# A change to a kernel

A Trainium2 kernel in raw Bass. Each change is traced through the code before it is run; then its result is given, and at the end why.

## The inputs

From the reference program:

~~~python
kernel_name = 'mk_cond_resid_d2_seqx_r8_51c48e'
~~~

The reference program's inputs, by name, type and shape:

~~~text
x: float32 [128, 32, 512]
itok_B_78_3631: int32 [128]
itok_B_6_15: int32 [128]
L0_cond_log_dt: float32 [32]
L0_cond_C: float32 [32, 64, 2]
L0_cond_log_A_real: float32 [32, 64]
L0_cond_A_imag: float32 [32, 64]
L0_cond_D: float32 [32]
L1_cond_base_weight: float32 [512, 512]
L1_cond_base_bias: float32 [512]
L1_cond_lora_A_w: float32 [32, 16, 512]
L1_cond_lora_B_w: float32 [32, 512, 16]
~~~

## The kernel

This version passes the check below. Lines that stand in the diff are not repeated here, as marked.

~~~python
import math
from contextlib import ExitStack
import concourse.bass as bass
from concourse import mybir
F32 = mybir.dt.float32
F32R = mybir.dt.float32r
I32 = mybir.dt.int32
ALU = mybir.AluOpType
ACT = mybir.ActivationFunctionType
P = 128
NB, NH, L = 128, 32, 512
NS = 64
LC = L // P
AD, R = 32, 16
NA, NC = 16, 32
BT = P // NH
NT = NB // BT
BR = BT * R
PAD = P + L
# ... lines 20 to 32 stand in the diff
            return ctx.enter_context(nc.sbuf_tensor(name, shape, dt))
        def pb(name, shape):
            return ctx.enter_context(nc.psum_tensor(name, shape, F32))
        def sem(name):
# ... lines 37 to 70 stand in the diff
        eye = sb("eye", [P, P])
        a_raw = sb("a_raw", [P, AD, LC * R])
# ... lines 73 to 95 stand in the diff
        xt_landed = [sem(f"xt_landed{s}") for s in range(TS)]
# ... lines 97 to 137 stand in the diff
                    sp.dma_start(b_raw[R * q:R * (q + 1), s, :],
                                 b_rows[bass.ds(i * R, R), :]).then_inc(b_landed[s], 16)
            def load_x_tile(t, s):
                sp.dma_start(x_t[:, s, :], x_tile[t]).then_inc(xt_landed[s], 16)
            def store(t, s):
                sp.wait_ge(o_done, t + 1)
# ... lines 144 to 149 stand in the diff
                sp.wait_ge(xlo_done, t + (1 - TS))
                load_x_tile(t, t % TS)
            with sp.Fori(1, NT // BS) as lap:
                for s in range(BS):
                    t = lap * BS + s
                    sp.wait_ge(bhi_done, t + (1 - BS))
                    sp.wait_ge(blo_done, t + (1 - BS))
                    load_b(t, s)
                    sp.wait_ge(xlo_done, t + (1 - TS))
                    load_x_tile(t, s % TS)
                    store(t - BS, s)
            for s in range(OS):
                store(NT - OS + s, s)
            for s in range(OS):
                sp.wait_ge(stored[s], 16 * (NT // OS))
        @block.gpsimd
        def _(pool):
            steps = [0]
            def link(ins):
# ... lines 169 to 201 stand in the diff
            pool.wait_ge(w_hi_done, 1)
            pool.wait_ge(w_eye, LC)
# ... lines 204 to 217 stand in the diff
            with pool.Fori(1, NT // TS) as lap:
                for s in range(TS):
                    pool.wait_ge(h_done, lap * TS + (s + 1 - TS))
                    gather(lap * TS + s, s)
# ... lines 222 to 257 stand in the diff
                    act.wait_ge(base_done, t + (1 - TS))
                act.activation(x_hi[:, s % TS, :, :].rearrange("p c n -> p (c n)"), x_t[:, s % TS, :],
                               ACT.Copy).then_inc(xhi_done, 1)
            def tile_b(t, s, lap, first):
                act.wait_ge(b_landed[s % BS], 16 * BT * (lap + 1))
# ... lines 263 to 273 stand in the diff
                tile_in(t, t, t < TS)
                tile_h(t - 1, t - 1, t - 1 < TS)
                tile_b(t, t, 0, t < TS)
            with act.Fori(1, NT // BS) as lap:
                for s in range(BS):
                    t = lap * BS + s
                    tile_in(t, s, False)
                    tile_h(t - 1, s + BS - 1, False)
                    tile_b(t, s, lap, False)
            tile_h(NT - 1, BS - 1, False)
        @block.vector
        def _(dve):
            steps = [0]
            def link(ins):
                steps[0] += 1
# ... lines 289 to 387 stand in the diff
                V.tensor_tensor(xt, xt, z_all[:, :, bass.ds(t * BT, BT), :].rearrange("p c b h -> p c (b h)"),
                                ALU.add).then_inc(x1_done, 1)
            def tile_in(t, s, first):
                dve.wait_ge(xhi_done, t + 1)
                if not first:
                    dve.wait_ge(base_done, t + (1 - TS))
                V.tensor_tensor(x_lo[:, s % TS, :, :].rearrange("p c n -> p (c n)"), x_t[:, s % TS, :],
                                x_hi[:, s % TS, :, :].rearrange("p c n -> p (c n)").bitcast(F32),
                                ALU.subtract).then_inc(xlo_done, 1)
            def tile_b(t, s, first):
                dve.wait_ge(bhi_done, t + 1)
                if not first:
                    dve.wait_ge(y_done, t + (1 - TS))
                V.tensor_tensor(b_hl[BR:P, s % TS, :], b_raw[:, s % BS, :],
# ... lines 402 to 410 stand in the diff
                                h_hi[0:BR, s % TS, :].bitcast(F32), ALU.subtract).then_inc(hlo_done, 1)
            def tile_out(t, s, lap, first):
                dve.wait_ge(y_done, t + 1)
                if not first:
# ... lines 415 to 421 stand in the diff
                last = isinstance(t, int) and t >= NT
                if not isinstance(t, int) or t >= 2:
                    tile_out(t - 2, s - 2, lap if s >= 2 else lap - 1, out_free)
                if not last:
                    tile_x1(t, s, lap * (OS // TS) + s // TS)
                    tile_in(t, s, free)
                if not isinstance(t, int) or 1 <= t <= NT:
                    tile_h(t - 1, s - 1, isinstance(t, int) and t - 1 < TS)
                if not last:
                    tile_b(t, s, free)
            for s in range(OS):
                step(s, s, 0, s < TS, True)
            for s in range(2):
                step(OS + s, s, 1, False, True)
            for s in range(2, OS):
                step(OS + s, s, 1, False, False)
            with dve.Fori(2, NT // OS) as lap:
                for s in range(OS):
                    step(lap * OS + s, s, lap, False, False)
            for s in range(2):
# ... lines 442 to 476 stand in the diff
                    pe.wait_ge(o_done, t + (1 - TS))
                terms = [(c, x, w) for c in range(LC) for x, w in ((x_hi, w_hi), (x_hi, w_lo), (x_lo, w_hi))]
                for n, (c, x, w) in enumerate(terms):
                    last = nc.tensor.matmul(y_ps[:, s, :], x[:, s, c, :], w[:, c, :], start=(n == 0), stop=False)
# ... lines 481 to 491 stand in the diff
                tile(t, t, True)
            with pe.Fori(1, NT // TS) as lap:
                for s in range(TS):
                    tile(lap * TS + s, s, False)
def kernel(**inputs):
    import numpy as np
    import concourse.bacc as bacc
    from concourse.bass_utils import run_bass_kernel_spmd
    g = {k: np.asarray(v) for k, v in inputs.items()}
    def both(a):
        return np.concatenate([a.T, a.T], axis=0)
# ... lines 503 to 519 stand in the diff
        "bias": g["L1_cond_base_bias"].reshape(1, L),
        "a_t": g["L1_cond_lora_A_w"].reshape(AD, R, LC, P).transpose(3, 0, 2, 1).reshape(P, AD, LC * R),
        "b_rows": g["L1_cond_lora_B_w"].transpose(0, 2, 1).reshape(AD * R, L),
    }
    arrays = {k: np.ascontiguousarray(v) for k, v in arrays.items()}
    nc = bacc.Bacc("TRN2", target_bir_lowering=False, num_devices=1)
    args = [nc.dram_tensor(k, a.shape, mybir.dt.from_np(a.dtype), kind="ExternalInput").ap()
            for k, a in arrays.items()]
    args.append(nc.dram_tensor("out", (NB * NH, L), F32, kind="ExternalOutput").ap())
    build(nc, *args)
    r = run_bass_kernel_spmd(nc, [arrays], core_ids=[0])
    return r.results[0]["out"].reshape(NB, NH, L)
~~~

## The check

Each version is built for the chip and then run in the instruction-level simulator with its race detector on. The run must end, and the outputs must be finite and agree with the reference within bounds. A version can fail by a data race, a semaphore race, a deadlock, NaN or inf, wrong values, a read of memory that it has not written, or a refusal by the build. The simulator fills memory that was never written with NaN and refuses most reads of bytes that still belong to an earlier tile.

## Change 1, to the kernel above

~~~diff
--- before.py
+++ after.py
@@ -20,13 +20,23 @@
 assert NA * NC == L and 2 * NS == P
 TWO_PI_HI = 6.28125
 TWO_PI_LO = 2 * math.pi - TWO_PI_HI
+PI = 3.1415925
 ROUND = 1.5 * 2.0 ** 23
+G = 8
+NG = NH // G
+NF = 2 * NA + NC
+LOG2_E = 1 / math.log(2)
+LN2_HI = 0.693359375
+LN2_LO = math.log(2) - LN2_HI
 XS = 4
-ZS = 2
+CS = 2
+ZS = 4
+KS = 2
 TS = 2
-BS = 4
-OS = 4
-def build(nc, x_conv, x_tile, params, phases, d_row, length, ids_row, w_t, bias, a_t, b_rows, out):
+BS = XS
+OS = XS
+assert TS == CS
+def build(nc, x_conv, x_tile, params, table, d_row, length, ids_row, w_t, bias, a_t, b_rows, out):
     ctx = ExitStack()
     with ctx:
         def sb(name, shape, dt=F32):
@@ -37,34 +47,39 @@
             return ctx.enter_context(nc.semaphore(name))
         k_pad = nc.dram_tensor("k_pad", (NH, PAD), F32, kind="Internal").ap()
         par = sb("par", [P, 5, NH])
-        ph = sb("ph", [P, 3, 4])
+        tab = sb("tab", [P, 3, NF])
         dt = sb("dt", [P, NH])
         ea = sb("ea", [P, NH])
         zr = sb("zr", [P, NH])
         zi = sb("zi", [P, NH])
-        sm = sb("sm", [P, 16, NH])
-        li = sb("li", [P, NA + NC], I32)
-        lf = sb("lf", [P, NA + NC])
-        TA, TC = NH * NA, NH * NC
-        gg = sb("gg", [P, NH, NA])
-        g2 = sb("g2", [P, NH, NA])
-        ee = sb("ee", [P, NH, NC])
-        k_sb = sb("k_sb", [NA, NH, NC])
-        d_at = sb("d_at", [NA, NH])
+        ez = sb("ez", [P, NH])
+        ex = sb("ex", [P, 4, NH])
+        ex_i = sb("ex_i", [P, NH], I32)
+        an = sb("an", [P, 2, 2, NH])
+        cs = sb("cs", [P, 2, NH])
+        sm = sb("sm", [P, 10, NH])
+        mag = sb("mag", [P, NH, NA + NC])
+        ang = sb("ang", [P, G, NF])
+        trn = sb("trn", [P, G, NF])
+        red = sb("red", [P, G, NF])
+        sines = sb("sines", [P, G, NF])
+        gg = sb("gg", [P, KS, G, NA])
+        g2 = sb("g2", [P, G, NA])
+        ee = sb("ee", [P, KS, G, NC])
+        k_sb = sb("k_sb", [NA, KS, G * NC])
+        d_sb = sb("d_sb", [1, NH * NC])
+        row0 = sb("row0", [1, NA])
         zero = sb("zero", [NH, P])
         pos = sb("pos", [P, LC, NB], I32)
         len_sb = sb("len_sb", [P, NB], I32)
         mask = sb("mask", [P, LC, NB])
         x_in = sb("x_in", [P, XS, L])
         strip = sb("strip", [P, XS, L])
+        xc_hi = sb("xc_hi", [P, CS, L], F32R)
+        xc_lo = sb("xc_lo", [P, CS, L], F32R)
+        s_hi = sb("s_hi", [P, CS, L], F32R)
+        s_lo = sb("s_lo", [P, CS, L], F32R)
         z_all = sb("z_all", [P, LC, NB, NH])
-        scratch = z_all[:, :, :, :].rearrange("p c b h -> p (c b h)")
-        mag = scratch[:, 0:TA + TC].rearrange("p (h a) -> p h a", h=NH)
-        ang = scratch[:, TA + TC:2 * (TA + TC)]
-        o = 2 * (TA + TC)
-        red = scratch[:, o:o + 2 * TA + TC]
-        o += 2 * TA + TC
-        trn = scratch[:, o:o + 2 * TA + TC]
         w_sb = sb("w_sb", [P, LC, L])
         w_hi = sb("w_hi", [P, LC, L], F32R)
         w_lo = sb("w_lo", [P, LC, L], F32R)
@@ -73,23 +88,25 @@
         a_hl = sb("a_hl", [P, AD, 2, LC * R], F32R)
         ids = sb("ids", [1, NB], I32)
         id_f = sb("id_f", [1, 2, NB])
-        ag = sb("ag", [P, TS, 2, LC, 2, BT, R], F32R)
-        own = sb("own", [P, BT, NH])
+        ag = sb("ag", [P, TS, LC, 2, BT, R], F32R)
+        own = sb("own", [BR, BT, NH])
         bias_sb = sb("bias_sb", [P, L])
         x_t = sb("x_t", [P, TS, L])
-        x_hi = sb("x_hi", [P, TS, LC, P], F32R)
-        x_lo = sb("x_lo", [P, TS, LC, P], F32R)
-        b_raw = sb("b_raw", [BR, BS, L])
+        x_hi = xc_hi[:, :, :].rearrange("p s (c n) -> p s c n", c=LC)
+        x_lo = xc_lo[:, :, :].rearrange("p s (c n) -> p s c n", c=LC)
+        b_raw = x_in[0:BR, :, :]
+        o_sb = strip
         b_hl = sb("b_hl", [P, TS, L], F32R)
-        h_m = sb("h_m", [P, TS, P])
+        h_b = sb("h_b", [BR, TS, P])
+        h_s = sb("h_s", [BR, TS, P])
+        h_m = sb("h_m", [BR, TS, P])
         h_hi = sb("h_hi", [P, TS, P], F32R)
         h_lo = sb("h_lo", [BR, TS, P], F32R)
-        o_sb = sb("o_sb", [P, OS, L])
-        k_ps = pb("k_ps", [P, 2, L])
+        k_ps = pb("k_ps", [P, KS, L])
         z_ps = pb("z_ps", [P, ZS, L])
         y_ps = pb("y_ps", [P, TS, L])
-        h_ps = pb("h_ps", [P, TS, L])
-        par_in, phase_in, d_in, len_in, ids_in = (sem(n) for n in ("par_in", "phase_in", "d_in", "len_in", "ids_in"))
+        h_ps = z_ps
+        par_in, table_in, d_in, len_in, ids_in = (sem(n) for n in ("par_in", "table_in", "d_in", "len_in", "ids_in"))
         w_in, a_in, bias_in = sem("w_in"), sem("a_in"), sem("bias_in")
         x_landed = [sem(f"x_landed{s}") for s in range(XS)]
         strip_landed = [sem(f"strip_landed{s}") for s in range(XS)]
@@ -97,41 +114,58 @@
         b_landed = [sem(f"b_landed{s}") for s in range(BS)]
         stored = [sem(f"stored{s}") for s in range(OS)]
         k_stored, pad_stored = sem("k_stored"), sem("pad_stored")
-        pool_step, dve_step, act_step = sem("pool_step"), sem("dve_step"), sem("act_step")
-        counters, exps0, z_ready = sem("counters"), sem("exps0"), sem("z_ready")
-        mags, exps1, reduced, sines = sem("mags"), sem("exps1"), sem("reduced"), sem("sines")
-        turn_ready = sem("turn_ready")
-        factors, k_done, k_ready, zeroed = sem("factors"), sem("k_done"), sem("k_ready"), sem("zeroed")
-        mask_ready, conv_done, x1_done = sem("mask_ready"), sem("conv_done"), sem("x1_done")
-        z_masked = sem("z_masked")
+        pool_step, dve_step = sem("pool_step"), sem("dve_step")
+        pos_ready, zeroed, ea_ready, zr_ready, ez_ready = (
+            sem(n) for n in ("pos_ready", "zeroed", "ea_ready", "zr_ready", "ez_ready"))
+        den_ready, exponents, mags, angle_ready, cs_ready, ct_ready = (
+            sem(n) for n in ("den_ready", "exponents", "mags", "angle_ready", "cs_ready", "ct_ready"))
+        reduced, sines_ready, factors, k_done, k_copied = (
+            sem(n) for n in ("reduced", "sines_ready", "factors", "k_done", "k_copied"))
+        conv_done, z_masked = sem("conv_done"), sem("z_masked")
+        x1_done = sem("x1_done")
+        xc_hi_done, xc_lo_done, s_hi_done, s_lo_done = (
+            sem(n) for n in ("xc_hi_done", "xc_lo_done", "s_hi_done", "s_lo_done"))
         w_eye, w_hi_done, w_split = sem("w_eye"), sem("w_hi_done"), sem("w_split")
         a_hi_done, a_split, ids_ready, own_ready = sem("a_hi_done"), sem("a_split"), sem("ids_ready"), sem("own_ready")
         gathered = sem("gathered")
         xhi_done, xlo_done, bhi_done, blo_done = sem("xhi_done"), sem("xlo_done"), sem("bhi_done"), sem("blo_done")
-        h_done, hm_done, hhi_done, hlo_done = sem("h_done"), sem("hm_done"), sem("hhi_done"), sem("hlo_done")
+        h_done, hb_done, hs_done, hm_done, hhi_done, hlo_done = (
+            sem(n) for n in ("h_done", "hb_done", "hs_done", "hm_done", "hhi_done", "hlo_done"))
         base_done, y_done, o_done = sem("base_done"), sem("y_done"), sem("o_done")
         block = ctx.enter_context(nc.Block())
         @block.sync
         def _(sp):
             sp.dma_start(par[:, :, :], params).then_inc(par_in, 16)
-            sp.dma_start(ph[:, :, :], phases).then_inc(phase_in, 16)
+            sp.dma_start(tab[:, :, :], table).then_inc(table_in, 16)
+            sp.dma_start(d_sb[:, :], d_row).then_inc(d_in, 16)
             sp.dma_start(ids[:, :], ids_row).then_inc(ids_in, 16)
-            sp.wait_ge(zeroed, 2)
-            sp.dma_start(d_at[0:1, :], d_row).then_inc(d_in, 16)
+            sp.wait_ge(zeroed, 1)
             sp.dma_start(k_pad[:, 0:P], zero[:, :]).then_inc(pad_stored, 16)
             sp.dma_start(len_sb[:, :], length.to_broadcast((P, NB))).then_inc(len_in, 16)
             def load_x(h, s):
                 sp.dma_start(x_in[:, s, :], x_conv[h]).then_inc(x_landed[s], 16)
+            def load_strip(h, s):
+                row = k_pad[bass.ds(h, 1), 1:1 + L]
+                src = bass.AP(tensor=row.tensor, offset=row.offset, ap=[[1, P], [1, L]])
+                sp.dma_start(strip[:, s, :], src).then_inc(strip_landed[s], 16)
             for s in range(XS):
                 load_x(s, s)
+            sp.dma_start(a_raw[:, :, :], a_t).then_inc(a_in, 16)
             sp.dma_start(w_sb[:, :, :], w_t).then_inc(w_in, 16)
-            sp.dma_start(a_raw[:, :, :], a_t).then_inc(a_in, 16)
             sp.dma_start(bias_sb[:, :], bias.to_broadcast((P, L))).then_inc(bias_in, 16)
+            sp.wait_ge(pad_stored, 16)
+            sp.wait_ge(k_stored, 16)
+            for s in range(XS):
+                load_strip(s, s)
             with sp.Fori(1, NH // XS) as lap:
+                sp.wait_ge(k_stored, lap * 8 + 16)
                 for s in range(XS):
-                    sp.wait_ge(conv_done, lap * XS + (s + 1 - XS))
-                    load_x(lap * XS + s, s)
-            sp.wait_ge(ids_ready, 4)
+                    h = lap * XS + s
+                    sp.wait_ge(xc_lo_done, h + (1 - XS))
+                    load_x(h, s)
+                    sp.wait_ge(s_lo_done, h + (1 - XS))
+                    load_strip(h, s)
+            sp.wait_ge(ids_ready, 1)
             def load_b(t, s):
                 for q in range(BT):
                     i = sp.value_load(ids[0:1, bass.ds(t * BT + q, 1)], min_val=0, max_val=AD - 1)
@@ -144,6 +178,7 @@
                 sp.dma_start(out[bass.ds(t * P, P), :], o_sb[:, s, :]).then_inc(stored[s], 16)
             for t in range(TS):
                 load_x_tile(t, t)
+            sp.wait_ge(xc_lo_done, NH)
             for t in range(BS):
                 load_b(t, t)
             for t in range(TS, BS):
@@ -169,33 +204,64 @@
                 steps[0] += 1
                 ins.then_inc(pool_step, 1)
                 pool.wait_ge(pool_step, steps[0])
-            nc.gpsimd.iota(li[:, 0:NA], pattern=[[NC, NA]], base=0, channel_multiplier=0)
-            nc.gpsimd.iota(li[:, NA:NA + NC], pattern=[[1, NC]], base=0,
-                           channel_multiplier=0).then_inc(counters, 1)
-            nc.gpsimd.memset(d_at[:, :], 0.0).then_inc(zeroed, 1)
-            nc.gpsimd.memset(zero[:, :], 0.0).then_inc(zeroed, 1)
-            pool.wait_ge(turn_ready, 1)
-            pool.wait_ge(z_ready, 1)
-            nc.gpsimd.tensor_tensor(mag[:, :, :], zr[:, :].unsqueeze(2).to_broadcast((P, NH, NA + NC)),
-                                    lf[:, :].unsqueeze(1).to_broadcast((P, NH, NA + NC)),
-                                    ALU.mult).then_inc(mags, 1)
-            nc.gpsimd.iota(pos[:, :, :], pattern=[[P, LC], [0, NB]], base=0,
-                           channel_multiplier=1).then_inc(counters, 1)
-            link(nc.gpsimd.memset(eye[:, :], 0.0))
-            link(nc.gpsimd.affine_select(out=eye[:, :], in_=eye[:, :], compare_op=ALU.not_equal, fill=1.0,
-                                         base=0, pattern=[[-1, P]], channel_multiplier=1))
-            link(nc.gpsimd.memset(own[:, :, :], 1.0))
-            for o in (0, BR):
-                half = own[o:o + BR, :, :]
-                link(nc.gpsimd.affine_select(out=half, in_=half, compare_op=ALU.is_ge, fill=0.0, base=0,
-                                             pattern=[[-R, BT], [0, NH]], channel_multiplier=1))
-                nc.gpsimd.affine_select(out=half, in_=half, compare_op=ALU.is_ge, fill=0.0, base=R - 1,
-                                        pattern=[[R, BT], [0, NH]], channel_multiplier=-1).then_inc(own_ready, 1)
-                pool.wait_ge(own_ready, 1 + o // BR)
+            g = nc.gpsimd
+            link(g.memset(zero[:, :], 0.0))
+            g.memset(row0[:, :], 0.0).then_inc(zeroed, 1)
+            pool.wait_ge(zeroed, 1)
+            g.memset(row0[:, 0:1], 1.0).then_inc(zeroed, 1)
+            g.iota(pos[:, :, :], pattern=[[P, LC], [0, NB]], base=0, channel_multiplier=1).then_inc(pos_ready, 1)
+            link(g.memset(eye[:, :], 0.0))
+            link(g.affine_select(out=eye[:, :], in_=eye[:, :], compare_op=ALU.not_equal, fill=1.0,
+                                 base=0, pattern=[[-1, P]], channel_multiplier=1))
+            link(g.memset(own[:, :, :], 1.0))
+            link(g.affine_select(out=own[:, :, :], in_=own[:, :, :], compare_op=ALU.is_ge, fill=0.0, base=0,
+                                 pattern=[[-R, BT], [0, NH]], channel_multiplier=1))
+            g.affine_select(out=own[:, :, :], in_=own[:, :, :], compare_op=ALU.is_ge, fill=0.0, base=R - 1,
+                            pattern=[[R, BT], [0, NH]], channel_multiplier=-1).then_inc(own_ready, 1)
+            pool.wait_ge(own_ready, 1)
+            pool.wait_ge(table_in, 16)
+            pool.wait_ge(zr_ready, 1)
+            g.tensor_tensor(mag[:, :, :], zr[:, :].unsqueeze(2).to_broadcast((P, NH, NA + NC)),
+                            tab[:, 0, NA:NF].unsqueeze(1).to_broadcast((P, NH, NA + NC)),
+                            ALU.mult).then_inc(exponents, 1)
+            pool.wait_ge(exponents, 1)
+            nr, ni, t1, t2, qr, qi = (sm[:, k, :] for k in range(6))
+            den, cr, ci = sm[:, 6, :], sm[:, 7, :], sm[:, 8, :]
+            ai, c_re, c_im = par[:, 1, :], par[:, 2, :], par[:, 3, :]
+            pool.wait_ge(ez_ready, 1)
+            pool.wait_ge(cs_ready, 1)
+            pool.wait_ge(den_ready, 1)
+            link(g.tensor_tensor(nr, ez[:, :], cs[:, 0, :], ALU.mult))
+            link(g.tensor_scalar(nr, nr, -1.0, 2.0, ALU.add, ALU.mult))
+            link(g.tensor_tensor(ni, ez[:, :], cs[:, 1, :], ALU.mult))
+            link(g.tensor_scalar(ni, ni, 2.0, None, ALU.mult))
+            link(g.tensor_tensor(t1, nr, ea[:, :], ALU.mult))
+            link(g.tensor_tensor(t2, ni, ai, ALU.mult))
+            link(g.tensor_tensor(t2, t2, t1, ALU.subtract))
+            link(g.tensor_tensor(qr, t2, den, ALU.mult))
+            link(g.tensor_tensor(t1, ni, ea[:, :], ALU.mult))
+            link(g.tensor_tensor(t2, nr, ai, ALU.mult))
+            link(g.tensor_tensor(t2, t2, t1, ALU.add))
+            link(g.tensor_tensor(qi, t2, den, ALU.mult))
+            link(g.tensor_tensor(t1, c_re, qr, ALU.mult))
+            link(g.tensor_tensor(t2, c_im, qi, ALU.mult))
+            link(g.tensor_tensor(cr, t1, t2, ALU.add))
+            link(g.tensor_tensor(t1, c_re, qi, ALU.mult))
+            link(g.tensor_tensor(t2, c_im, qr, ALU.mult))
+            g.tensor_tensor(ci, t2, t1, ALU.subtract).then_inc(ct_ready, 1)
+            pool.wait_ge(ct_ready, 1)
+            pool.wait_ge(ids_in, 16)
+            link(g.tensor_copy(id_f[:, 1, :], ids[:, :]))
+            link(g.tensor_scalar(id_f[:, 0, :], id_f[:, 1, :], 0.0, float(AD), ALU.is_lt, ALU.mult))
+            link(g.tensor_tensor(id_f[:, 1, :], id_f[:, 1, :], id_f[:, 0, :], ALU.add))
+            link(g.tensor_scalar(id_f[:, 0, :], id_f[:, 1, :], 0.0, float(AD - 1), ALU.max, ALU.min))
+            g.tensor_copy(ids[:, :], id_f[:, 0, :]).then_inc(ids_ready, 1)
+            pool.wait_ge(ids_ready, 1)
             pool.wait_ge(w_in, 16)
             for c in range(LC):
                 d = w_sb[:, c, c * P:(c + 1) * P]
-                nc.gpsimd.tensor_tensor(d, d, eye[:, :], ALU.add).then_inc(w_eye, 1)
+                g.tensor_tensor(d, d, eye[:, :], ALU.add).then_inc(w_eye, 1)
+            pool.wait_ge(w_eye, LC)
             pool.wait_ge(a_hi_done, 1)
             nc.gpsimd.tensor_tensor(a_hl[:, :, 1, :], a_raw[:, :, :], a_hl[:, :, 0, :].bitcast(F32),
                                     ALU.subtract).then_inc(a_split, 1)
@@ -204,14 +270,18 @@
             nc.gpsimd.tensor_tensor(w_lo[:, :, :], w_sb[:, :, :], w_hi[:, :, :].bitcast(F32),
                                     ALU.subtract).then_inc(w_split, 1)
             pool.wait_ge(a_split, 1)
-            pool.wait_ge(ids_ready, 4)
+            def split_x(h, s):
+                pool.wait_ge(xc_hi_done, h + 1)
+                g.tensor_tensor(xc_lo[:, s % CS, :], x_in[:, s, :], xc_hi[:, s % CS, :].bitcast(F32),
+                                ALU.subtract).then_inc(xc_lo_done, 1)
+            with pool.Fori(0, NH // XS) as lap:
+                for s in range(XS):
+                    split_x(lap * XS + s, s)
             def gather(t, s):
                 for q in range(BT):
                     i = pool.value_load(ids[0:1, bass.ds(t * BT + q, 1)], min_val=0, max_val=AD - 1)
-                    src = a_hl[:, bass.ds(i, 1), :, :].bitcast(F32).rearrange("p o e (c r) -> p (o e c) r", c=LC)
-                    for d in range(2):
-                        last = nc.gpsimd.tensor_copy(
-                            ag[:, s, :, :, d, q, :].rearrange("p e c r -> p (e c) r"), src)
+                    src = a_hl[:, bass.ds(i, 1), :, :].bitcast(F32).rearrange("p o e (c r) -> p (o e) c r", c=LC)
+                    last = g.tensor_copy(ag[:, s, :, :, q, :].rearrange("p c e r -> p e c r"), src)
                 last.then_inc(gathered, 1)
             for t in range(TS):
                 gather(t, t)
@@ -222,36 +292,50 @@
         @block.scalar
         def _(act):
             act.wait_ge(par_in, 16)
-            nc.scalar.activation(dt[:, :], par[:, 4, :], ACT.Exp).then_inc(exps0, 1)
-            nc.scalar.activation(ea[:, :], par[:, 0, :], ACT.Exp).then_inc(exps0, 1)
-            act.wait_ge(z_ready, 1)
-            nc.scalar.activation(sm[:, 0, :], zr[:, :], ACT.Exp).then_inc(exps1, 1)
-            act.wait_ge(mags, 1)
-            nc.scalar.activation(mag[:, :, :], mag[:, :, :], ACT.Exp).then_inc(exps1, 1)
-            act.wait_ge(phase_in, 16)
-            act.wait_ge(reduced, 1)
-            nc.scalar.activation(sm[:, 1:3, :], sm[:, 3:5, :], ACT.Sin).then_inc(sines, 1)
-            for n, (o, e) in enumerate(((0, TA), (TA, 2 * TA), (2 * TA, 2 * TA + TC))):
-                act.wait_ge(reduced, n + 2)
-                nc.scalar.activation(trn[:, o:e], red[:, o:e], ACT.Sin, bias=ph[:, n, 0:1]).then_inc(sines, 1)
-            def load_strip(h, s):
-                row = k_pad[bass.ds(h, 1), 1:1 + L]
-                src = bass.AP(tensor=row.tensor, offset=row.offset, ap=[[1, P], [1, L]])
-                act.dma_start(strip[:, s, :], src).then_inc(strip_landed[s], 16)
+            nc.scalar.activation(ea[:, :], par[:, 0, :], ACT.Exp).then_inc(ea_ready, 1)
+            act.wait_ge(exponents, 1)
+            nc.scalar.activation(mag[:, :, :], mag[:, :, :], ACT.Exp).then_inc(mags, 1)
+            act.wait_ge(angle_ready, 1)
+            nc.scalar.activation(cs[:, :, :], an[:, 0, :, :], ACT.Sin).then_inc(cs_ready, 1)
+            def group_sines(k):
+                act.wait_ge(reduced, k + 1)
+                nc.scalar.activation(sines[:, :, :], red[:, :, :], ACT.Sin).then_inc(sines_ready, 1)
+            def group_store(k):
+                s = k % KS
+                act.wait_ge(k_done, k + 1)
+                if k >= KS:
+                    act.wait_ge(k_stored, 16 * (k - 1))
+                nc.scalar.activation(k_sb[:, s, :], k_ps[0:NA, s, 0:G * NC], ACT.Copy).then_inc(k_copied, 1)
+                act.wait_ge(k_copied, k + 1)
+                if k >= 1:
+                    act.wait_ge(k_stored, 16 * k)
+                act.dma_start(k_pad[k * G:(k + 1) * G, P:PAD].rearrange("h (a c) -> a h c", a=NA),
+                              k_sb[:, s, :].rearrange("a (h c) -> a h c", c=NC)).then_inc(k_stored, 16)
+            def split(h, s, lap, first):
+                act.wait_ge(x_landed[s], 16 * (lap + 1))
+                if not first:
+                    act.wait_ge(conv_done, h + (1 - CS))
+                act.activation(xc_hi[:, s % CS, :], x_in[:, s, :], ACT.Copy).then_inc(xc_hi_done, 1)
+                act.wait_ge(strip_landed[s], 16 * (lap + 1))
+                act.activation(s_hi[:, s % CS, :], strip[:, s, :], ACT.Copy).then_inc(s_hi_done, 1)
+            group_sines(0)
             act.wait_ge(a_in, 16)
             nc.scalar.activation(a_hl[:, :, 0, :], a_raw[:, :, :], ACT.Copy).then_inc(a_hi_done, 1)
+            group_store(0)
+            group_sines(1)
             act.wait_ge(w_eye, LC)
             nc.scalar.activation(w_hi[:, :, :], w_sb[:, :, :], ACT.Copy).then_inc(w_hi_done, 1)
-            act.wait_ge(k_ready, 2)
-            act.dma_start(k_pad[:, P:PAD].rearrange("h (a c) -> a h c", a=NA), k_sb[:, :, :]).then_inc(k_stored, 16)
-            act.wait_ge(k_stored, 16)
-            act.wait_ge(pad_stored, 16)
-            for s in range(XS):
-                load_strip(s, s)
-            with act.Fori(1, NH // XS) as lap:
+            group_store(1)
+            for h in range(2 * G):
+                split(h, h % XS, h // XS, h < CS)
+                k, i = h // G + 2, h % G
+                if i == 4:
+                    group_sines(k)
+                if i == 7:
+                    group_store(k)
+            with act.Fori(2 * G // XS, NH // XS) as lap:
                 for s in range(XS):
-                    act.wait_ge(conv_done, lap * XS + (s + 1 - XS))
-                    load_strip(lap * XS + s, s)
+                    split(lap * XS + s, s, lap, False)
             def tile_in(t, s, first):
                 act.wait_ge(x1_done, t + 1)
                 if not first:
@@ -263,11 +347,16 @@
                 if not first:
                     act.wait_ge(y_done, t + (1 - TS))
                 act.activation(b_hl[0:BR, s % TS, :], b_raw[:, s % BS, :], ACT.Copy).then_inc(bhi_done, 1)
+            def tile_hb(t, s):
+                act.wait_ge(h_done, t + 1)
+                act.activation(h_b[:, s % TS, :], h_ps[BR:P, s % TS, 0:P], ACT.Copy).then_inc(hb_done, 1)
             def tile_h(t, s, first):
+                tile_hb(t, s)
                 act.wait_ge(hm_done, t + 1)
                 if not first:
                     act.wait_ge(y_done, t + (1 - TS))
-                act.activation(h_hi[:, s % TS, :], h_m[:, s % TS, :], ACT.Copy).then_inc(hhi_done, 1)
+                for o in (0, BR):
+                    act.activation(h_hi[o:o + BR, s % TS, :], h_m[:, s % TS, :], ACT.Copy).then_inc(hhi_done, 1)
             tile_in(0, 0, True)
             tile_b(0, 0, 0, True)
             for t in range(1, BS):
@@ -289,99 +378,109 @@
                 ins.then_inc(dve_step, 1)
                 dve.wait_ge(dve_step, steps[0])
             V = nc.vector
-            dve.wait_ge(counters, 1)
-            V.tensor_copy(lf[:, :], li[:, :]).then_inc(turn_ready, 1)
+            def exp(dst, x):
+                c, k, r, q = (ex[:, n, :] for n in range(4))
+                link(V.tensor_scalar(c, x, -87.3, 88.0, ALU.max, ALU.min))
+                link(V.tensor_scalar(k, c, LOG2_E, ROUND, ALU.mult, ALU.add))
+                link(V.tensor_scalar(k, k, -ROUND, None, ALU.add))
+                link(V.scalar_tensor_tensor(r, k, -LN2_HI, c, ALU.mult, ALU.add))
+                link(V.scalar_tensor_tensor(r, k, -LN2_LO, r, ALU.mult, ALU.add))
+                link(V.tensor_scalar(ex_i[:, :], k, 127.0, 2.0 ** 23, ALU.add, ALU.mult))
+                link(V.tensor_scalar(q, r, 1 / 5040, None, ALU.mult))
+                for n in range(6, 0, -1):
+                    link(V.scalar_tensor_tensor(q, q, 1 / math.factorial(n), r, ALU.add, ALU.mult))
+                return V.scalar_tensor_tensor(dst, q, 1.0, ex_i[:, :].bitcast(F32), ALU.add, ALU.mult)
             dve.wait_ge(par_in, 16)
-            dve.wait_ge(exps0, 2)
-            V.scalar_tensor_tensor(zr[:, :], ea[:, :], -1.0, dt[:, :], ALU.mult, ALU.mult).then_inc(z_ready, 1)
+            link(exp(dt[:, :], par[:, 4, :]))
+            dve.wait_ge(ea_ready, 1)
+            V.scalar_tensor_tensor(zr[:, :], ea[:, :], -1.0, dt[:, :], ALU.mult, ALU.mult).then_inc(zr_ready, 1)
             link(V.tensor_tensor(zi[:, :], par[:, 1, :], dt[:, :], ALU.mult))
-            dve.wait_ge(turn_ready, 1)
-            V.tensor_tensor(ang[:, 0:TA].rearrange("p (h a) -> p h a", a=NA),
-                            zi[:, :].unsqueeze(2).to_broadcast((P, NH, NA)),
-                            lf[:, 0:NA].unsqueeze(1).to_broadcast((P, NH, NA)), ALU.mult).then_inc(dve_step, 1)
-            link(V.tensor_tensor(ang[:, TA:TA + TC].rearrange("p (h a) -> p h a", a=NC),
-                                 zi[:, :].unsqueeze(2).to_broadcast((P, NH, NC)),
-                                 lf[:, NA:NA + NC].unsqueeze(1).to_broadcast((P, NH, NC)), ALU.mult))
-            steps[0] += 1
+            for n, turns in ((0, 0.25), (1, 0.0)):
+                V.tensor_scalar(an[:, 1, n, :], zi[:, :], 1 / (2 * math.pi), turns, ALU.mult,
+                                ALU.add).then_inc(dve_step, 1)
+            steps[0] += 2
             dve.wait_ge(dve_step, steps[0])
-            def reduce_angle(dst, tmp, src, phase, turns, lo, hi):
-                link(V.tensor_scalar(tmp, src, 1 / (2 * math.pi), turns, ALU.mult, ALU.add))
-                link(V.tensor_scalar(tmp, tmp, ROUND, -ROUND, ALU.add, ALU.add))
-                link(V.scalar_tensor_tensor(dst, tmp, -TWO_PI_HI, src, ALU.mult, ALU.add))
-                link(V.scalar_tensor_tensor(dst, tmp, -TWO_PI_LO, dst, ALU.mult, ALU.add))
-                return V.tensor_scalar(dst, dst, lo, hi, ALU.max, ALU.min)
-            PI = 3.1415925
-            link(reduce_angle(sm[:, 3, :], sm[:, 5, :], zi[:, :], 0.0, 0.0, -PI, PI))
-            link(reduce_angle(sm[:, 6, :], sm[:, 5, :], zi[:, :], 0.0, 0.25, -PI - math.pi / 2, PI - math.pi / 2))
-            link(V.tensor_scalar(sm[:, 4, :], sm[:, 6, :], math.pi / 2, PI, ALU.add, ALU.min))
-            V.tensor_scalar(sm[:, 4, :], sm[:, 4, :], -PI, None, ALU.max).then_inc(reduced, 1)
-            dve.wait_ge(phase_in, 16)
-            for n, (src, o) in enumerate(((ang[:, 0:TA], 0), (ang[:, 0:TA], TA), (ang[:, TA:TA + TC], 2 * TA))):
-                w = src.shape[1]
-                reduce_angle(red[:, o:o + w], trn[:, o:o + w], src, None, ph[:, n, 1:2],
-                             ph[:, n, 2:3], ph[:, n, 3:4]).then_inc(reduced, 1)
-            nr, ni, den, t1, t2, qr, qi = (sm[:, k, :] for k in (7, 8, 9, 10, 11, 12, 13))
-            cr, ci = sm[:, 14, :], sm[:, 15, :]
-            ai = par[:, 1, :]
-            dve.wait_ge(exps1, 1)
-            dve.wait_ge(sines, 1)
-            link(V.tensor_tensor(nr, sm[:, 0, :], sm[:, 2, :], ALU.mult))
-            link(V.tensor_scalar(nr, nr, -1.0, None, ALU.add))
-            link(V.tensor_tensor(ni, sm[:, 0, :], sm[:, 1, :], ALU.mult))
-            link(V.tensor_tensor(t1, ea[:, :], ea[:, :], ALU.mult))
-            link(V.tensor_tensor(t2, ai, ai, ALU.mult))
-            link(V.tensor_tensor(t1, t1, t2, ALU.add))
-            link(V.reciprocal(den, t1))
-            link(V.tensor_tensor(t1, nr, ea[:, :], ALU.mult))
-            link(V.tensor_tensor(t2, ni, ai, ALU.mult))
-            link(V.tensor_tensor(t2, t2, t1, ALU.subtract))
-            link(V.scalar_tensor_tensor(qr, t2, 2.0, den, ALU.mult, ALU.mult))
-            link(V.tensor_tensor(t1, ni, ea[:, :], ALU.mult))
-            link(V.tensor_tensor(t2, nr, ai, ALU.mult))
-            link(V.tensor_tensor(t2, t2, t1, ALU.add))
-            link(V.scalar_tensor_tensor(qi, t2, -2.0, den, ALU.mult, ALU.mult))
-            link(V.tensor_tensor(t1, par[:, 2, :], qr, ALU.mult))
-            link(V.tensor_tensor(t2, par[:, 3, :], qi, ALU.mult))
-            link(V.tensor_tensor(cr, t1, t2, ALU.subtract))
-            link(V.tensor_tensor(t1, par[:, 2, :], qi, ALU.mult))
-            link(V.tensor_tensor(t2, par[:, 3, :], qr, ALU.mult))
-            link(V.tensor_tensor(ci, t1, t2, ALU.add))
-            f1 = trn[:, 0:TA].rearrange("p (h a) -> p h a", a=NA)
-            f2 = trn[:, TA:2 * TA].rearrange("p (h a) -> p h a", a=NA)
-            fe = trn[:, 2 * TA:2 * TA + TC].rearrange("p (h a) -> p h a", a=NC)
-            dve.wait_ge(exps1, 2)
-            dve.wait_ge(sines, 3)
-            link(V.tensor_tensor(gg[:, :, :], f1, cr.unsqueeze(2).to_broadcast((P, NH, NA)), ALU.mult))
-            link(V.tensor_tensor(g2[:, :, :], f2, ci.unsqueeze(2).to_broadcast((P, NH, NA)), ALU.mult))
-            link(V.tensor_tensor(gg[:, :, :], gg[:, :, :], g2[:, :, :], ALU.add))
-            V.tensor_tensor(gg[:, :, :], gg[:, :, :], mag[:, :, 0:NA], ALU.mult).then_inc(factors, 1)
-            dve.wait_ge(sines, 4)
-            V.tensor_tensor(ee[:, :, :], fe, mag[:, :, NA:NA + NC], ALU.mult).then_inc(factors, 1)
-            dve.wait_ge(k_done, 1)
-            link(V.tensor_copy(k_sb[:, :, :], k_ps[0:NA, :, :].rearrange("p u (h c) -> p (u h) c", c=NC)))
-            k_0 = k_sb[:, :, 0]
-            dve.wait_ge(d_in, 16)
-            V.tensor_tensor(k_0, k_0, d_at[:, :], ALU.add).then_inc(k_ready, 2)
-            dve.wait_ge(ids_in, 16)
-            V.tensor_scalar(id_f[:, 0, :], ids[:, :], 0.0, float(AD), ALU.is_lt, ALU.mult).then_inc(ids_ready, 1)
-            dve.wait_ge(ids_ready, 1)
-            V.tensor_tensor(id_f[:, 1, :], ids[:, :], id_f[:, 0, :], ALU.add).then_inc(ids_ready, 1)
-            dve.wait_ge(ids_ready, 2)
-            V.tensor_scalar(id_f[:, 0, :], id_f[:, 1, :], 0.0, float(AD - 1), ALU.max, ALU.min).then_inc(ids_ready, 1)
-            dve.wait_ge(ids_ready, 3)
-            V.tensor_copy(ids[:, :], id_f[:, 0, :]).then_inc(ids_ready, 1)
-            dve.wait_ge(counters, 2)
-            dve.wait_ge(len_in, 16)
-            link(V.tensor_tensor(mask[:, :, :], pos[:, :, :],
-                                 len_sb[:, :].unsqueeze(1).to_broadcast((P, LC, NB)), ALU.is_lt))
+            turns, angle = an[:, 1, :, :], an[:, 0, :, :]
+            link(V.tensor_scalar(turns, turns, ROUND, -ROUND, ALU.add, ALU.add))
+            link(V.scalar_tensor_tensor(angle, turns, -TWO_PI_HI, zi[:, :].unsqueeze(1).to_broadcast((P, 2, NH)),
+                                        ALU.mult, ALU.add))
+            link(V.scalar_tensor_tensor(angle, turns, -TWO_PI_LO, angle, ALU.mult, ALU.add))
+            link(V.tensor_scalar(an[:, 0, 0, :], an[:, 0, 0, :], math.pi / 2, None, ALU.add))
+            V.tensor_scalar(angle, angle, -PI, PI, ALU.max, ALU.min).then_inc(angle_ready, 1)
+            dve.wait_ge(zr_ready, 1)
+            exp(ez[:, :], zr[:, :]).then_inc(ez_ready, 1)
+            ai, den = par[:, 1, :], sm[:, 6, :]
+            link(V.tensor_tensor(sm[:, 9, :], ea[:, :], ea[:, :], ALU.mult))
+            link(V.tensor_tensor(den, ai, ai, ALU.mult))
+            link(V.tensor_tensor(den, den, sm[:, 9, :], ALU.add))
+            V.reciprocal(den, den).then_inc(den_ready, 1)
+            cr, ci = sm[:, 7, :], sm[:, 8, :]
+            l_col = tab[:, 0, :].unsqueeze(1).to_broadcast((P, G, NF))
+            turn_col = tab[:, 1, :].unsqueeze(1).to_broadcast((P, G, NF))
+            phase_col = tab[:, 2, :].unsqueeze(1).to_broadcast((P, G, NF))
+            def group(k):
+                hs, s = slice(k * G, (k + 1) * G), k % KS
+                wide = lambda a, n: a[:, hs].unsqueeze(2).to_broadcast((P, G, n))
+                def angles():
+                    link(V.tensor_tensor(ang[:, :, :], wide(zi, NF), l_col, ALU.mult))
+                def whole_turns():
+                    link(V.scalar_tensor_tensor(trn[:, :, :], ang[:, :, :], 1 / (2 * math.pi), turn_col,
+                                                ALU.mult, ALU.add))
+                    link(V.tensor_scalar(trn[:, :, :], trn[:, :, :], ROUND, -ROUND, ALU.add, ALU.add))
+                def reduce_hi():
+                    if k:
+                        dve.wait_ge(sines_ready, k)
+                    link(V.scalar_tensor_tensor(red[:, :, :], trn[:, :, :], -TWO_PI_HI, ang[:, :, :],
+                                                ALU.mult, ALU.add))
+                def reduce_lo():
+                    link(V.scalar_tensor_tensor(red[:, :, :], trn[:, :, :], -TWO_PI_LO, red[:, :, :],
+                                                ALU.mult, ALU.add))
+                def bound():
+                    link(V.tensor_tensor(red[:, :, :], red[:, :, :], phase_col, ALU.add))
+                    V.tensor_scalar(red[:, :, :], red[:, :, :], -PI, PI, ALU.max, ALU.min).then_inc(reduced, 1)
+                def multiply():
+                    dve.wait_ge(ct_ready, 1)
+                    dve.wait_ge(sines_ready, k + 1)
+                    if k >= KS:
+                        dve.wait_ge(k_done, k + 1 - KS)
+                    link(V.tensor_tensor(gg[:, s, :, :], sines[:, :, 0:NA], wide(cr, NA), ALU.mult))
+                    link(V.tensor_tensor(g2[:, :, :], sines[:, :, NA:2 * NA], wide(ci, NA), ALU.mult))
+                    link(V.tensor_tensor(gg[:, s, :, :], gg[:, s, :, :], g2[:, :, :], ALU.add))
+                def scale():
+                    dve.wait_ge(mags, 1)
+                    V.tensor_tensor(gg[:, s, :, :], gg[:, s, :, :], mag[:, hs, 0:NA], ALU.mult).then_inc(factors, 1)
+                    V.tensor_tensor(ee[:, s, :, :], sines[:, :, 2 * NA:NF], mag[:, hs, NA:NA + NC],
+                                    ALU.mult).then_inc(factors, 1)
+                return [angles, whole_turns, reduce_hi, reduce_lo, bound, multiply, scale]
+            dve.wait_ge(table_in, 16)
+            for k in range(2):
+                for do in group(k):
+                    do()
+                if k == 0:
+                    dve.wait_ge(pos_ready, 1)
+                    dve.wait_ge(len_in, 16)
+                    link(V.tensor_tensor(mask[:, :, :], pos[:, :, :],
+                                         len_sb[:, :].unsqueeze(1).to_broadcast((P, LC, NB)), ALU.is_lt))
             m2 = mask[:, :, :].rearrange("p c b -> p (c b)")
+            def split(h, s):
+                dve.wait_ge(s_hi_done, h + 1)
+                V.tensor_tensor(s_lo[:, s % CS, :], strip[:, s, :], s_hi[:, s % CS, :].bitcast(F32),
+                                ALU.subtract).then_inc(s_lo_done, 1)
             def head(h, s):
                 dve.wait_ge(conv_done, h + 1)
                 V.tensor_tensor(z_all[:, :, :, bass.ds(h, 1)].rearrange("p c b o -> p (c b o)"),
                                 z_ps[:, s % ZS, :], m2, ALU.mult).then_inc(z_masked, 1)
-            with dve.Fori(0, NH // ZS) as lap:
-                for s in range(ZS):
-                    head(lap * ZS + s, s)
+            for h in range(2 * G):
+                split(h, h % XS)
+                if h:
+                    head(h - 1, h - 1)
+                if h % G < 7:
+                    group(h // G + 2)[h % G]()
+            with dve.Fori(2 * G // XS, NH // XS) as lap:
+                for s in range(XS):
+                    split(lap * XS + s, s)
+                    head(lap * XS + s - 1, s - 1)
+            head(NH - 1, NH - 1)
             def tile_x1(t, s, lap):
                 dve.wait_ge(xt_landed[s % TS], 16 * (lap + 1))
                 xt = x_t[:, s % TS, :].rearrange("p (c n) -> p c n", c=LC)
@@ -402,9 +501,13 @@
                                 b_hl[0:BR, s % TS, :].bitcast(F32), ALU.subtract).then_inc(blo_done, 1)
             def tile_h(t, s, first):
                 dve.wait_ge(h_done, t + 1)
-                V.tensor_tensor(h_m[:, s % TS, :], h_ps[:, s % TS, 0:P],
+                dve.wait_ge(hb_done, t + 1)
+                V.tensor_tensor(h_s[:, s % TS, :], h_ps[0:BR, s % TS, 0:P], h_b[:, s % TS, :],
+                                ALU.add).then_inc(hs_done, 1)
+                dve.wait_ge(hs_done, t + 1)
+                V.tensor_tensor(h_m[:, s % TS, :], h_s[:, s % TS, :],
                                 own[:, :, :].rearrange("p b h -> p (b h)"), ALU.mult).then_inc(hm_done, 1)
-                dve.wait_ge(hhi_done, t + 1)
+                dve.wait_ge(hhi_done, 2 * t + 2)
                 if not first:
                     dve.wait_ge(y_done, t + (1 - TS))
                 V.tensor_tensor(h_lo[:, s % TS, :], h_m[0:BR, s % TS, :],
@@ -415,7 +518,7 @@
                     dve.wait_ge(stored[s % OS], 16 * lap)
                 V.tensor_tensor(o_sb[:, s % OS, :], y_ps[:, s % TS, :], bias_sb[:, :],
                                 ALU.add).then_inc(o_done, 1)
-            dve.wait_ge(own_ready, 2)
+            dve.wait_ge(own_ready, 1)
             dve.wait_ge(bias_in, 16)
             dve.wait_ge(z_masked, NH)
             def step(t, s, lap, free, out_free):
@@ -442,35 +545,48 @@
                 step(NT + s, s, NT // OS, False, False)
         @block.tensor
         def _(pe):
-            pe.wait_ge(factors, 2)
-            for h in range(NH):
-                u, o = divmod(h * NC, L)
-                last = nc.tensor.matmul(k_ps[0:NA, u, o:o + NC], gg[:, h, :], ee[:, h, :], start=True, stop=True)
-            last.then_inc(k_done, 1)
-            def head(s, lap, evacuated):
-                pe.wait_ge(x_landed[s], 16 * (lap + 1))
-                pe.wait_ge(strip_landed[s], 16 * (lap + 1))
-                if evacuated is not None:
-                    pe.wait_ge(z_masked, evacuated)
-                for m in range(LC):
-                    last = nc.tensor.matmul(z_ps[:, s % ZS, m * P:L], strip[:, s, m * P:(m + 1) * P], x_in[:, s, 0:L - m * P],
-                                            start=(m == 0), stop=(m == LC - 1))
+            pe.wait_ge(d_in, 16)
+            pe.wait_ge(zeroed, 2)
+            def group(k):
+                s = k % KS
+                pe.wait_ge(factors, 2 * (k + 1))
+                if k >= KS:
+                    pe.wait_ge(k_copied, k + 1 - KS)
+                nc.tensor.matmul(k_ps[0:NA, s, 0:G * NC], row0[:, :], d_sb[:, k * G * NC:(k + 1) * G * NC],
+                                 start=True, stop=False)
+                for i in range(G):
+                    last = nc.tensor.matmul(k_ps[0:NA, s, i * NC:(i + 1) * NC], gg[:, s, i, :], ee[:, s, i, :],
+                                            start=False, stop=(i == G - 1))
+                last.then_inc(k_done, 1)
+            def head(h, s, first):
+                pe.wait_ge(xc_lo_done, h + 1)
+                pe.wait_ge(s_lo_done, h + 1)
+                if not first:
+                    pe.wait_ge(z_masked, h + (1 - ZS))
+                terms = [(m, t, x) for m in range(LC) for t, x in ((s_hi, xc_hi), (s_hi, xc_lo), (s_lo, xc_hi))]
+                for n, (m, t, x) in enumerate(terms):
+                    last = nc.tensor.matmul(z_ps[:, s % ZS, m * P:L], t[:, s % CS, m * P:(m + 1) * P],
+                                            x[:, s % CS, 0:L - m * P], start=(n == 0), stop=(n == len(terms) - 1))
                 last.then_inc(conv_done, 1)
-            for s in range(XS):
-                head(s, 0, s + 1 - ZS if s >= ZS else None)
-            with pe.Fori(1, NH // XS) as lap:
+            group(0)
+            group(1)
+            for h in range(2 * G):
+                head(h, h % XS, h < ZS)
+                if h % G == 6:
+                    group(h // G + 2)
+            with pe.Fori(2 * G // XS, NH // XS) as lap:
                 for s in range(XS):
-                    head(s, lap, lap * XS + (s + 1 - ZS))
+                    head(lap * XS + s, s, False)
             def tile(t, s, first):
                 s %= TS
                 pe.wait_ge(gathered, t + 1)
                 pe.wait_ge(xhi_done, t + 1)
                 pe.wait_ge(xlo_done, t + 1)
                 if not first:
-                    pe.wait_ge(hm_done, t + (1 - TS))
-                terms = [(c, a, x) for c in range(LC) for a, x in ((0, x_hi), (0, x_lo), (1, x_hi))]
-                for n, (c, a, x) in enumerate(terms):
-                    last = nc.tensor.matmul(h_ps[:, s, 0:P], ag[:, s, a, c, :, :, :].rearrange("p d b r -> p (d b r)"),
+                    pe.wait_ge(hs_done, t + (1 - TS))
+                terms = [(c, x) for c in range(LC) for x in (x_hi, x_lo)]
+                for n, (c, x) in enumerate(terms):
+                    last = nc.tensor.matmul(h_ps[:, s, 0:P], ag[:, s, c, :, :, :].rearrange("p e b r -> p (e b r)"),
                                             x[:, s, c, :], start=(n == 0), stop=(n == len(terms) - 1))
                 last.then_inc(h_done, 1)
                 if not first:
@@ -481,11 +597,12 @@
                 last.then_inc(base_done, 1)
                 pe.wait_ge(bhi_done, t + 1)
                 pe.wait_ge(blo_done, t + 1)
-                pe.wait_ge(hhi_done, t + 1)
+                pe.wait_ge(hhi_done, 2 * t + 2)
                 pe.wait_ge(hlo_done, t + 1)
                 nc.tensor.matmul(y_ps[:, s, :], h_hi[:, s, :], b_hl[:, s, :], start=False, stop=False)
                 nc.tensor.matmul(y_ps[:, s, :], h_lo[:, s, :], b_hl[0:BR, s, :],
                                  start=False, stop=True).then_inc(y_done, 1)
+            pe.wait_ge(z_masked, NH)
             pe.wait_ge(w_hi_done, 1)
             pe.wait_ge(w_split, 1)
             for t in range(TS):
@@ -503,17 +620,20 @@
     c = g["L0_cond_C"]
     params = np.stack([both(g["L0_cond_log_A_real"]), both(g["L0_cond_A_imag"]), both(c[..., 0]), both(c[..., 1]),
                        np.broadcast_to(g["L0_cond_log_dt"][None, :], (P, NH))], axis=1)
-    pi, top = math.pi, 3.1415925
-    phases = np.zeros((P, 3, 4), np.float32)
-    for half, angles in enumerate(((pi / 2, pi, pi / 2), (0.0, pi / 2, pi))):
-        for n, a in enumerate(angles):
-            phases[half * NS:(half + 1) * NS, n] = (a, a / (2 * pi), -top - a, top - a)
+    table = np.zeros((P, 3, NF), np.float32)
+    table[:, 0] = np.concatenate([NC * np.arange(NA), NC * np.arange(NA), np.arange(NC)])
+    for half, phases in enumerate(((0.25, 0.5, 0.25), (0.0, 0.25, 0.5))):
+        turns = np.repeat(phases, (NA, NA, NC))
+        table[half * NS:(half + 1) * NS, 1] = turns
+        table[half * NS:(half + 1) * NS, 2] = 2 * math.pi * turns
+    d_row = np.zeros((NH, NC), g["L0_cond_D"].dtype)
+    d_row[:, 0] = g["L0_cond_D"]
     arrays = {
         "x_conv": g["x"].transpose(1, 2, 0).reshape(NH, LC, P, NB).transpose(0, 2, 1, 3)[:, ::-1].reshape(NH, P, L),
         "x_tile": g["x"].reshape(NT, P, LC, P).transpose(0, 3, 2, 1).reshape(NT, P, L),
         "params": params,
-        "phases": phases,
-        "d_row": g["L0_cond_D"].reshape(1, NH),
+        "table": table,
+        "d_row": d_row.reshape(1, NH * NC),
         "length": g["itok_B_78_3631"].reshape(1, NB),
         "ids_row": g["itok_B_6_15"].reshape(1, NB),
         "w_t": g["L1_cond_base_weight"].T.reshape(LC, P, L).transpose(1, 0, 2),
~~~

### Trace

1. Hunks in order.
- Constants: PI, G=8, NG=4, NF=64, XS=4, CS=2, ZS=4, KS=2, BS=OS=4; `phases` becomes `table`.
- Buffers: `tab`, `ex`, `an`, `cs`, grouped `gg`/`ee`/`k_sb`, `xc_hi/lo`, `s_hi/lo`; scratch views of `z_all` go; `x_hi`, `x_lo`, `b_raw`, `o_sb`, `h_ps` become aliases.
- Semaphores renamed or added; `k_stored` now counts several stores.
- SP: strip loads move here, with `k_stored` waits; x loads gated by `xc_lo_done`.
- Pool: constants, coefficients `cr`/`ci`, ids, `split_x`, smaller gather.
- ACT: grouped sines and stores, hi splits, `tile_hb`.
- DVE: polynomial exp, angle groups, strip lo splits, mask multiply, `hs_done`.
- PE: group matmuls with a D row, three-term convolution, two-term `h`.
- Host: `table`, padded `d_row`.

2. Space. PSUM: `k_ps` 2 banks, `z_ps` 4, `y_ps` 2, which is 8 of 8; `h_ps = z_ps` adds none. SBUF per partition, summed in bytes: small parameters to `sm` 4,736; `mag` 6,144; ang/trn/red/sines 8,192; `gg`, `g2`, `ee`, `k_sb` 5,632; `d_sb`, `row0`, `zero` 4,672; `pos`, `len_sb`, `mask` 4,608; `x_in`, `strip` 16,384; the four split buffers 16,384; `z_all` 65,536; w trio 24,576; eye and a 25,088; ids 1,536; `ag`, `own`, bias 6,656; `x_t`, `b_hl` 8,192; h buffers 5,120. The total is about 203,456, under the limit of about 208 KiB.

3. Operands. BR = 4*16 = 64. `h_b` is `h_ps[BR:P]` copied by ACT to partitions 0 to 63, a single-input move. `h_s` then adds one PSUM input and one SBUF input, which respects the one-PSUM-input rule for VectorE in the Trainium skill's PSUM page. Pool touches no PSUM in the added lines. These close.

4. Does the D row accumulate properly in `k_ps`? `row0` matmul has `start=True` over columns 0 to 255 of bank s; the eight following have `start=False`, each adding on bits just set. Slot s is reused after `k_copied >= k+1-KS`. `row0[:,0:1]` is set at `zeroed` 2, which PE waits for. This closes.

5. Are the split buffers reused too early? For h=2, slot 0: ACT waits `conv_done >= 1`, so head 0 has read `xc_hi` and `s_hi`. `s_lo` for h=2 follows `s_hi_done >= 3`, hence also follows `conv_done >= 1`; `xc_lo` likewise through `xc_hi_done`. PE waits `xc_lo_done` and `s_lo_done` at h+1. `z_ps` slot h%4 is rewritten after `z_masked >= h-3`. No unordered access here.

6. Do the interleaved groups stall one another? Group 2 on DVE: `bound` at h=4, `multiply` at h=5, `scale` at h=6. ACT runs `group_sines(2)` after split(4), which needs `reduced >= 3`, met by DVE at h=4. PE runs `group(2)` after head(6); it needs `factors >= 6`, given at DVE h=6. ACT `group_store(2)` after split(7) needs `k_done >= 3`. Split(7) needs `conv_done >= 6`, so no cycle. Group 3 repeats this eight heads later.

7. How many increments does `k_stored` get? `group_store` has one `then_inc(k_stored, 16)`. Calls: `group_store(0)`, `group_store(1)`, then in `for h in range(2 * G)` at i==7: h=7 gives k=2, h=15 gives k=3. That is four stores, NG = 32/8 = 4, covering all 32 rows. The old single store on ACT was removed. Final value: 64.

8. What does SP ask of it? First `sp.wait_ge(k_stored, 16)`, then strips 0 to 3 of group 0. Then `sp.Fori(1, NH // XS)` with NH//XS = 8 and `sp.wait_ge(k_stored, lap * 8 + 16)`. The upper bound is exclusive: the sister loop `sp.Fori(1, NT // BS)` with t = lap*BS + s runs to NT-1 only that way. Laps are 1 to 7.
- Lap 1: 24, passed once store 1 is in; heads 4 to 7 need only 16.
- Lap 2: 32, heads 8 to 11, met by stores 0 and 1.
- Lap 3: 40, needs store 2, after ACT split(7), whose strip was loaded at lap 1. Met.
- Lap 4: 48, met.
- Lap 5: 56, needs store 3 after split(15), strips from lap 3. Met.
- Lap 6: 64, met with the final value.
- Lap 7: 72. The semaphore stops at 64.

9. Could another increment bring 72? The pad store raises `pad_stored`, the strips raise `strip_landed`, the output stores raise `stored`. ACT is done with groups before its `act.Fori(2 * G // XS, NH // XS)`, which calls only `split`. No printed line raises `k_stored` a fifth time.

10. Consequence: at lap 7 SP never issues `load_x` or `load_strip` for heads 28 to 31. ACT split(28) waits `x_landed[0] >= 16 * 8`, which stays at 112. Pool waits for `xc_hi_done` 29, DVE for `s_hi_done` 29, PE for `xc_lo_done` 29. SP also never reaches the tile loads, so nothing releases anyone.

11. Remaining places. `b_raw` aliases `x_in`; SP waits `xc_lo_done >= NH` before `load_b`, and that count follows ACT's reads too. `o_sb` aliases `strip`; DVE waits `z_masked >= NH` before tiles. `h_ps` over `z_ps` is guarded by PE's `pe.wait_ge(z_masked, NH)`. The stores are serialised by `act.wait_ge(k_stored, 16 * k)`, so the partial thresholds 24, 40, 56 each belong to one store.

12. Forecast: space, operands and buffer reuse close, but lap 7 of SP's strip loop waits for 72 on a semaphore that ends at 64. This holds on every schedule, so the version should hang with all engines waiting around head 28.

Verdict before the run: it deadlocks (chance of passing: 3 in 100).

### Result

The version failed with a semaphore race.

~~~text
SemaphoreRace: SP (I-2709) waits for semaphore $126 k_stored >= 24, which can be met part-way through Activation (I-1323) (incremented it to 32): on hardware the wait may pass before all of it has landed.
~~~

## Trying a fix

The message says that SP's wait for `k_stored` >= 24 can pass while Activation's I-1323 is still raising it to 32. That is lap 1 of `sp.wait_ge(k_stored, lap * 8 + 16)`, a line the change added. Each `group_store` adds 16, and a DMA's 16 arrives in parts, so 24 lies half-way through store 1 and proves nothing about its data. Laps 3 and 5 ask for 40 and 56, the same slip. Lap 7 asks for 72, while four stores end at 64, which step 8 found. Each lap loads four heads and a group has eight, so the right counts are 16, 32, 32, 48, 48, 64, 64 for laps 1 to 7. A repair has to supply those whole-store counts. They are not linear in `lap`, so a Python loop supplies them as constants.

~~~diff
--- before.py
+++ after.py
@@ -158,6 +158,6 @@
             for s in range(XS):
                 load_strip(s, s)
-            with sp.Fori(1, NH // XS) as lap:
-                sp.wait_ge(k_stored, lap * 8 + 16)
+            for lap in range(1, NH // XS):
+                sp.wait_ge(k_stored, 16 * (lap * XS // G + 1))
                 for s in range(XS):
                     h = lap * XS + s
~~~

Every threshold now equals the total after a whole store, and `act.wait_ge(k_stored, 16 * k)` keeps a later store from adding before the earlier one has landed. The largest threshold, 64, is the final count, so the hang at lap 7 goes too. `load_x` and `load_strip` already take integer heads in the first strips. The loop unrolls to 28 heads, a modest growth. The remaining risk is a fault further on, in the tile phase or the numerics, that the race hid. Chance of passing: 80 in 100.

The patched version passed the check.

The run confirms that the thresholds 16, 32, 48 and 64 clear the race; the patched version was not run on a chip. The patch cures the fault and also removes the 72, but the hang at lap 7 never showed in a run, so it rests on the count alone. No order is added beyond the stores that each lap's heads need. The try's "A repair has to supply those whole-store counts" is too strict: laps 1, 3, 5 and 7 only repeat a count already waited for, and need no wait of their own. What is given up is SP's rolled loop for those loads.

## Why change 1 failed

The deciding rule is in the Trainium skill's page on DMA: only a transfer's full count of 16 means that its data has landed, and an intermediate value does not tell which bytes have. Before the change one store filled `k_pad[:, P:PAD]`, and ACT's own `act.wait_ge(k_stored, 16)` asked for all of it.

By the code, the early pass alone harms no chip. Heads 4 to 7 read rows of group 0, covered by the earlier wait for 16; laps 3 and 5 likewise serve groups already waited for by 32 and 48. A chip would, however, hang at lap 7 (not run): a wait above the sum of all increments never passes.

The trace in hindsight. Step 11 went wrong: "so the partial thresholds 24, 40, 56 each belong to one store" was taken as a clearance. Serialised stores show which DMA is landing, but not that it has landed. Step 8 had already computed 24 and passed it with "passed once store 1 is in", when 24 can pass before store 1 is in. It let 40 and 56 by in the same way.

Step 12 then forecast only the hang at lap 7, on the ground that it holds on every schedule. The wait for 24 is reached at lap 1, also on every schedule, so it is met earlier.

The arithmetic of steps 7 to 9 stands by the code, though no run reached lap 7 of the failing version. The patched version's `range(1, NH // XS)` ends at lap 7 as well.

To carry over. When one DMA store is divided into several on the same semaphore, compute each wait's threshold for every lap: where each store adds 16, it should be a multiple of 16, count every store whose data the lap reads, and be no more than the stores' total. A threshold below the total also needs each store that it does not count to start only after the counted ones have landed, as `act.wait_ge(k_stored, 16 * k)` makes them do here, or after the wait has passed; otherwise a later store's parts can fill the count.
